# A change to a kernel

A Trainium2 kernel in Tile. Each change is traced through the code before it is run; then its result is given, and at the end why.

## The inputs

From the reference program:

~~~python
kernel_name = 'mk_hybrid_d1_jaxref_r4_ea9ce1'
~~~

The reference program's inputs, by name, type and shape:

~~~text
L0_attn_a_x: float32 [4, 1024, 512]
L0_attn_a_in_proj_w: float32 [2192, 512]
L0_attn_a_conv_w: float32 [1152, 4]
L0_attn_a_conv_b: float32 [1152]
L0_attn_a_dt_bias: float32 [16]
L0_attn_a_A_log: float32 [16]
L0_attn_a_D: float32 [16]
L0_attn_a_norm_w: float32 [1024]
L0_attn_a_out_proj_w: float32 [512, 1024]
L0_attn_b_in_proj_w: float32 [512, 2368]
L0_attn_b_conv_w: float32 [1280, 4]
L0_attn_b_conv_b: float32 [1280]
L0_attn_b_A_log: float32 [64]
L0_attn_b_D: float32 [64]
L0_attn_b_dt_bias: float32 [64]
L0_attn_b_norm_w: float32 [1024]
L0_attn_b_out_proj_w: float32 [1024, 512]
L0_ffn_in_gamma: float32 [512]
L0_ffn_in_beta: float32 [512]
L0_ffn_agg_w: float32 [512, 512]
L0_ffn_agg_b: float32 [512]
L0_ffn_pn_gamma: float32 [512]
L0_ffn_pn_beta: float32 [512]
L0_ffn_d1_w: float32 [512, 2048]
L0_ffn_d1_b: float32 [2048]
L0_ffn_d2_w: float32 [2048, 512]
L0_ffn_d2_b: float32 [512]
L0_ffn_bc_w: float32 [512, 512]
L0_ffn_bc_b: float32 [512]
L0_ffn_gate_w: float32 [512, 512]
L0_ffn_gate_b: float32 [512]
L0_ffn_out_gamma: float32 [512]
L0_ffn_out_beta: float32 [512]
~~~

## The kernel

This version passes the check below. Parts that the changes do not touch are left out, as marked.

~~~python
from contextlib import ExitStack
import concourse.bass as bass
import concourse.tile as tile
from concourse import mybir
from concourse.masks import make_identity
from concourse._compat import with_exitstack
F32 = mybir.dt.float32
BF16 = mybir.dt.bfloat16
F16 = mybir.dt.float16
AF = mybir.ActivationFunctionType
ALU = mybir.AluOpType
PSUM = bass.MemoryType.PSUM
P = 128
GC = 2
GT = GC * P
D = 512
KD = D // P
E = 1024
KE = E // P
FF = 2048
KF = FF // P
TAPS = 4
HIST = TAPS - 1
A_MIN = -200.0
A_SCALE = 2.0**-40
A_LOG_MAX = 88.0
A_ROUND = 1.5 * 2.0**15
LO_SCALE = 2.0**10
LOG_TERMS = [0.24393907, 0.21398561, 0.28620207, 0.3999871, 0.6666668, 2.0]
MASKED = -(2.0**15)
class Mixer:
    def __init__(self, name, heads, state, c_at, mup_z, mup_conv, eps, norm_after_gate):
        self.name = name
        self.heads = heads
        self.head = E // heads
        self.state = state
        self.mup_z = mup_z
        self.mup_conv = mup_conv
        self.eps = eps
        self.norm_after_gate = norm_after_gate
        self.conv = E + 2 * state
        self.tiles = self.conv // P
        self.z0 = 0
        self.h0 = E
        self.bc0 = 2 * E
        self.dt0 = E + self.conv
        self.cols = self.dt0 + heads
        self.c_tile, self.c_part = c_at
MIX_A = Mixer("a", 16, 64, (KE, 64), 1.0, 1.0, 1e-6, True)
MIX_B = Mixer("b", 64, 128, (KE + 1, 0), 0.25, 0.5, 1e-5, False)
# ... lines 51 to 88 left out
):
    nc = tc.nc
    NB, S, _ = x.shape
    NCH = S // P
    NT = NB * NCH
    const = ctx.enter_context(tc.tile_pool(name="const", bufs=1))
    xp = ctx.enter_context(tc.tile_pool(name="xp", bufs=6, reuse_waits="tile"))
    dr = ctx.enter_context(tc.tile_pool(name="dr", bufs=1, space=bass.MemoryType.DRAM))
    wts = ctx.enter_context(tc.tile_pool(name="wts", bufs=1))
    pp = ctx.enter_context(tc.tile_pool(name="pp", bufs=2, reuse_waits="tile"))
# ... lines 99 to 101 left out
    for part in ("a", "b"):
        streams.append([dr.tile([P, D], F32, tag=f"x{part}{i}", name=f"x{part}{i}") for i in range(NT)])
    streams.append([out_rows[i] for i in range(NT)])
    def load_x(src, i, name):
        t = xp.tile([P, D], F32, tag="x", name=name)
        nc.sync.dma_start(t, src[i])
        return t
    def load_big(tag, shape, src, name, parts):
        t = wts.tile(shape, F32, tag=tag, name=name)
        v = src.rearrange("(k p) n -> p k n", p=P)
        for i, (k0, k1, n0, n1) in enumerate(parts):
            eng = nc.sync if i % 2 == 0 else nc.gpsimd
            eng.dma_start(t[:, k0:k1, n0:n1], v[:, k0:k1, n0:n1])
        return t
    first_x = [load_x(x_rows, i, f"x_first{i}") for i in range(GC)]
    ident = const.tile([P, P], F32, tag="ident", name="ident")
    make_identity(nc, ident)
    ones = const.tile([P, P], F32, tag="ones", name="ones")
    nc.vector.memset(ones, 1.0)
    le = const.tile([P, P], F32, tag="le", name="le")
    nc.gpsimd.affine_select(
        out=le, in_=ones, compare_op=ALU.is_ge, fill=0.0, base=0, pattern=[[1, P]], channel_multiplier=-1
    )
    gt = const.tile([P, P], F32, tag="gt", name="gt")
    nc.gpsimd.affine_select(
        out=gt, in_=ones, compare_op=ALU.is_gt, fill=0.0, base=0, pattern=[[-1, P]], channel_multiplier=1
    )
    later = const.tile([P, P], BF16, tag="later", name="later")
    nc.vector.tensor_scalar(later, le, 1.0, -MASKED, ALU.subtract, ALU.mult)
    ident16 = const.tile([P, P], BF16, tag="ident16", name="ident16")
    nc.vector.tensor_copy(ident16, ident)
    neg_half = const.tile([P, 1], F32, tag="neg_half", name="neg_half")
    nc.vector.memset(neg_half, -0.5)
    def rsqrt(v):
        nc.gpsimd.tensor_tensor(v, v, neg_half[: v.shape[0]], ALU.pow)
    def layer_stats(pool, src, eps, tag, name, out=None):
        n = src.shape[0]
        st = pool.tile([P, 6], F32, tag=f"st_{tag}", name=f"st_{name}")
        nc.vector.bn_stats(st[:n], src)
        mv = pool.tile([P, 2], F32, tag=f"mv_{tag}", name=f"mv_{name}") if out is None else out
        nc.vector.bn_aggr(mv[:n], st[:n])
        nc.vector.tensor_scalar_add(mv[:n, 1:2], mv[:n, 1:2], eps)
        rsqrt(mv[:n, 1:2])
        return mv[:n]
    def normalize(dst, src, mv):
        nc.vector.tensor_scalar(dst, src, mv[:, 0:1], mv[:, 1:2], ALU.subtract, ALU.mult)
    def mixer(m, in_w, conv_w, conv_b, dt_bias, A_log, Dv, norm_w, out_w, src, dst, first, stats, last_step=None):
        NH, HD, N = m.heads, m.head, m.state
        HB = 4
        HT = P // HD
        HALF = NH // 2
        CT = max(HD, 32)
        CG = P // CT
        HC = CT // HD
        HW = 2 * HC - 1
        TS = NH // 16
        HP = max(NH, 32)
        LB = 4
        SH = P // N
        SW = E // SH
        NE = 2 * NH + NH // SH
        def state_at(half):
            return (slice(half * N, half * N + N), slice(0, 512)) if SH == 2 else (slice(0, N), slice(half * 512, half * 512 + 512))
        stack = ExitStack()
        with stack:
            wk = stack.enter_context(tc.tile_pool(name=f"wk_{m.name}", bufs=1, reuse_waits="tile"))
            sm = stack.enter_context(tc.tile_pool(name=f"sm_{m.name}", bufs=2, reuse_waits="tile"))
            p_mm = stack.enter_context(tc.tile_pool(name=f"mm_{m.name}", bufs=7, space=PSUM))
            p_y = stack.enter_context(tc.tile_pool(name=f"y_{m.name}", bufs=1, space=PSUM))
            dram = stack.enter_context(tc.tile_pool(name=f"cs_{m.name}", bufs=2, space=bass.MemoryType.DRAM))
            def mm(name):
                return p_mm.tile([P, 512], F32, tag="mm", name=name)
# ... lines 174 to 177 left out
            cw = wk.tile([P, m.tiles, TAPS], F32, tag="cw", name=f"cw_{m.name}")
            nc.sync.dma_start(cw, conv_w)
            cb = wk.tile([P, m.tiles], F32, tag="cb", name=f"cb_{m.name}")
            nc.sync.dma_start(cb, conv_b)
            nw = wk.tile([P, KE], F32, tag="nw", name=f"nw_{m.name}")
            nc.sync.dma_start(nw, norm_w)
            dtb = wk.tile([P, NH], F32, tag="dtb", name=f"dtb_{m.name}")
            nc.sync.dma_start(dtb, dt_bias.partition_broadcast(P))
            Ab = wk.tile([P, NH], F32, tag="Ab", name=f"Ab_{m.name}")
            nc.sync.dma_start(Ab, A_log.partition_broadcast(P))
            Dc = wk.tile([P, KE], F32, tag="Dc", name=f"Dc_{m.name}")
            d_heads = Dv.rearrange("(e h) -> h e", h=HT)
            for h in range(HT):
                nc.sync.dma_start(
                    Dc[h * HD : (h + 1) * HD, :], d_heads[h : h + 1, :].to_broadcast([HD, KE])
                )
            w_out = load_big("w2", [P, KE, D], out_w, f"w_out_{m.name}", [(0, KE, 0, D)])
            nc.vector.tensor_scalar_mul(cw, cw, 0.5 * m.mup_conv)
            nc.vector.tensor_scalar_mul(cb, cb, 0.5)
            nc.vector.tensor_scalar_min(Ab, Ab, A_LOG_MAX)
            nc.scalar.activation(Ab, Ab, AF.Exp)
            nc.vector.tensor_scalar_mul(Ab, Ab, -A_SCALE)
            for e in range(KE):
                nc.vector.tensor_scalar_mul(w_out[:, e, :], w_out[:, e, :], nw[:, e : e + 1])
            hdts = [
                wk.tile([P, NH // HC, HW, HD], F32, tag=f"hdt{i}", name=f"hdt_{m.name}_{i}") for i in range(2)
            ]
            if HC > 1:
                for t in hdts:
                    nc.gpsimd.memset(t, 0.0)
            eye = ident.rearrange("p (r w) -> p r w", w=32)
            flags = wk.tile([P, 2 * HB + 3], F32, tag="flags", name=f"flags_{m.name}")
            for i, at in enumerate(
                [slice(2 + h + 10 * lo, 7 + h + 10 * lo, 4) for lo in (0, 1) for h in range(HB)]
                + [slice(10 * lo, 10 * lo + 2) for lo in (0, 1)]
                + [slice(20, 21)]
            ):
                nc.vector.tensor_reduce(flags[:, i : i + 1], eye[:, :, at], mybir.AxisListType.XY, ALU.add)
            heads4, first2, row20 = flags[:, :HB], flags[:, 2 * HB : 2 * HB + 1], flags[:, 2 * HB + 2 :]
            nc.vector.scalar_tensor_tensor(
                heads4, flags[:, HB : 2 * HB], 1.0 / LO_SCALE, heads4, ALU.mult, ALU.add
            )
            nc.vector.scalar_tensor_tensor(
                first2, flags[:, 2 * HB + 1 : 2 * HB + 2], 1.0 / LO_SCALE, first2, ALU.mult, ALU.add
            )
            pasts, sums = [], []
            for i in range(2):
                past = wk.tile([P, TS, P], F16, tag=f"past{i}", name=f"past_{m.name}_{i}")
                nc.vector.tensor_scalar_mul(
                    past.rearrange("p t s -> p (t s)"), first2.to_broadcast([P, TS * P]), -1.0
                )
                nc.vector.tensor_scalar(past[:, :, 64:], past[:, :, 64:], row20, None, ALU.add)
                upto = wk.tile([P, TS, HB, P], F16, tag=f"upto{i}", name=f"upto_{m.name}_{i}")
                for t in range(TS):
                    nc.vector.tensor_copy(upto[:, t], heads4.unsqueeze(2).to_broadcast([P, HB, P]))
                    nc.vector.scalar_tensor_tensor(
                        upto[:, t, :, :64],
                        row20.unsqueeze(1).to_broadcast([P, HB, 64]),
                        MASKED,
                        upto[:, t, :, :64],
                        ALU.mult,
                        ALU.add,
                    )
                pasts.append(past)
                sums.append(upto)
            sign = wk.tile([P, 1], F32, tag="sign", name=f"sign_{m.name}")
            nc.vector.memset(sign, -1.0)
            nc.vector.memset(sign[HP : 2 * HP], -LO_SCALE)
            gc = 0.5 * m.mup_z
            later_on = []
            def catch_up():
                while later_on:
                    later_on.pop(0)()
            small = []
            def large(*args, **kw):
                nc.tensor.matmul(*args, **kw)
                if small:
                    small.pop(0)()
            def finish(part):
                while any(p is part for p, _ in pending):
                    small.pop(0)()
            pending = []
            def defer(part, steps, first=False):
                runs = []
                for n, step in enumerate(steps):
                    last = n == len(steps) - 1
                    if last:
                        pending.append((part, None))
                    def run(step=step, last=last):
                        step()
                        if last:
                            pending[:] = [p for p in pending if p[0] is not part]
                    runs.append(run)
                small[:] = runs + small if first else small + runs
            class Group:
                def __init__(self, b, g):
                    self.b, self.g = b, g
                    self.tag = f"{m.name}_{b}_{g}"
                    self.xs = []
                    self.early = {}
                    for c in range(GC):
                        i = b * NCH + g * GC + c
                        self.xs.append(first[i] if i < len(first) else load_x(src, i, f"x_{self.tag}_{c}"))
                    tiles = [b * NCH + g * GC + c for c in range(GC)]
                    self.steps = [] if last_step is None else [last_step(i, x) for i, x in zip(tiles, self.xs)]
            def norm(f, prev):
                tag = f.tag
                mv = sm.tile([P, GC, 3], F32, tag="mv_x", name=f"mv_{tag}")
                def measure(c):
                    st = sm.tile([P, 6], F32, tag="st_x", name=f"st_{tag}_{c}")
                    nc.vector.bn_stats(st, f.xs[c])
                    nc.vector.bn_aggr(mv[:, c, 0:2], st)
                    nc.vector.tensor_scalar_add(mv[:, c, 1:2], mv[:, c, 1:2], 1e-5)
                    rsqrt(mv[:, c, 1:2])
                if f.steps:
                    for n in range(6):
                        for c in reversed(range(GC)):
                            if 0 <= n - 2 * c < 4:
                                next(f.steps[c])
                            if n - 2 * c == 3:
                                measure(c)
# ... lines 299 to 305 left out
                for c in range(GC):
                    nc.vector.scalar_tensor_tensor(mv[:, c, 2:3], mv[:, c, 0:1], -1.0, mv[:, c, 1:2], ALU.mult, ALU.mult)
                    xn = wk.tile([P, D], F32, tag="xn", name=f"xn_{tag}_{c}", bufs=2)
                    nc.scalar.activation(xn, f.xs[c], AF.Identity, bias=mv[:, c, 2:3], scale=mv[:, c, 1:2])
                    xns.append(xn)
                yield
                yield
                if not f.steps:
                    yield
                xnT = f.xnT = wk.tile([P, KD, HIST + GT], F32, tag="xnT", name=f"xnT_{tag}", bufs=3)
# ... lines 316 to 319 left out
                def turn(c, k, tps={}):
                    if k == 0:
                        tps[c] = mm(f"tpx_{tag}_{c}")
                    nc.tensor.transpose(tps[c][:, k * P : (k + 1) * P], xns[c][:, k * P : (k + 1) * P], ident)
                    if k == KD - 1:
                        nc.scalar.copy(
                            xnT[:, :, HIST + c * P : HIST + (c + 1) * P], tps[c].rearrange("p (k t) -> p k t", k=KD)
                        )
                defer(xnT, [lambda c=c, k=k: turn(c, k) for c in range(GC) for k in range(KD)])
                yield
            def front(f, behind):
# ... lines 331 to 333 left out
                f.Bc = wk.tile([N, GT], F32, tag="Bc", name=f"Bc_{tag}", bufs=2)
                f.Cc = wk.tile([P, GT], F32, tag="Cc", name=f"Cc_{tag}", bufs=2)
                f.hs = []
                us = {}
                def convolve(j):
# ... lines 339 to 347 left out
                    u = us[j] = wk.tile([P, GT], F32, tag="u", name=f"u_{tag}_{j}", bufs=3)
# ... lines 349 to 351 left out
                    for k in range(1, TAPS):
                        nc.vector.scalar_tensor_tensor(
                            u, ps[:, k : k + GT], cw[:, j, k : k + 1], u, ALU.mult, ALU.add
                        )
                def silu(j):
                    u = us.pop(j)
                    th = wk.tile([P, GT], F32, tag="th", name=f"th_{tag}_{j}", bufs=2)
                    nc.scalar.activation(th, u, AF.Tanh)
                    if j >= KE:
                        if j == KE:
                            nc.vector.scalar_tensor_tensor(f.Bc, th[:N], 1.0, u[:N], ALU.add, ALU.mult)
                        if j == m.c_tile:
                            q = slice(m.c_part, m.c_part + N)
                            for i in range(SH):
                                nc.vector.scalar_tensor_tensor(
                                    f.Cc[i * N : i * N + N], th[q], 1.0, u[q], ALU.add, ALU.mult
                                )
                        return
                    if j % 2 == 0:
                        f.hs.append(wk.tile([P, 2, GT], F32, tag="h", name=f"h_{tag}_{j}", bufs=8))
                    nc.vector.scalar_tensor_tensor(f.hs[-1][:, j % 2, :], th, 1.0, u, ALU.add, ALU.mult)
                v = sm.tile([P, GC, NH], F32, tag="v", name=f"v_{tag}", bufs=1)
                pds = []
                def project_dt(c, k):
                    if k == 0:
                        pds.append(mm(f"pd_{tag}_{c}"))
                    nc.tensor.matmul(
                        pds[c][:, :NH],
                        xnT[:, k, HIST + c * P : HIST + (c + 1) * P],
                        w_in[:, k, m.dt0 : m.dt0 + NH],
                        start=(k == 0),
                        stop=(k == KD - 1),
                    )
                    if k == KD - 1:
                        nc.vector.tensor_add(v[:, c, :], pds[c][:, :NH], dtb)
                defer(v, [lambda c=c, k=k: project_dt(c, k) for c in range(GC) for k in range(KD)], True)
                f.zs = []
                held = []
                def gate(n):
# ... lines 391 to 403 left out
                    if q == 1:
                        tz = wk.tile([P, 512], F32, tag="t2k", name=f"tz_{tag}_{rr}", bufs=4)
                        nc.scalar.activation(tz, pz, AF.Tanh, scale=gc)
                        later_on.append(lambda: gated(pz, tz))
                def gated(pz, tz):
                    z = wk.tile([P, 2, GT], F32, tag="z", name=f"z_{tag}_{len(f.zs)}", bufs=7)
                    nc.vector.scalar_tensor_tensor(z.rearrange("p e t -> p (e t)"), tz, 1.0, pz, ALU.add, ALU.mult)
                    f.zs.append(z)
                def softplus():
                    finish(v)
                    dt = f.dt = sm.tile([P, GC, NH], F32, tag="dt", name=f"dt_{tag}")
                    nc.vector.tensor_scalar_max(dt, v, 0.0)
                    nc.vector.scalar_tensor_tensor(v, dt, -2.0, v, ALU.mult, ALU.add)
                    yield
                    exu = wk.tile([P, 512], F32, tag="t2k", name=f"exu_{tag}", bufs=4)
# ... lines 419 to 429 left out
                    for term in LOG_TERMS[1:-1]:
                        nc.vector.scalar_tensor_tensor(v, v, term, u1, ALU.add, ALU.mult)
                    nc.vector.scalar_tensor_tensor(v, v, LOG_TERMS[-1], ex, ALU.add, ALU.mult)
                    nc.vector.tensor_add(dt, dt, v)
                    yield
                    a = f.a = sm.tile([P, GC, NH], F32, tag="a", name=f"a_{tag}")
                    nc.vector.tensor_mul(a, dt, Ab.unsqueeze(1).to_broadcast([P, GC, NH]))
                    nc.vector.tensor_scalar(a, a, A_MIN * A_SCALE, 1.0 / A_SCALE, ALU.max, ALU.mult)
                    parts = wk.tile([P, 512], F32, tag="t2k", name=f"parts_{tag}", bufs=4)
                    parts = parts[:, : GC * 2 * HP].rearrange("p (c i h) -> p c i h", c=GC, i=2)
                    if HP > NH:
                        nc.gpsimd.memset(parts, 0.0)
                    hi, lo = parts[:, :, 0, :NH], parts[:, :, 1, :NH]
                    nc.vector.tensor_scalar(hi, a, A_ROUND, A_ROUND, ALU.add, ALU.subtract)
                    nc.vector.tensor_sub(lo, a, hi)
                    yield
                    yield
                    pcs = mm(f"pcs_{tag}")
                    for c in range(GC):
                        nc.tensor.matmul(
                            pcs[: 2 * HP, c * P : (c + 1) * P],
                            parts[:, c, :, :].rearrange("p i h -> p (i h)"),
                            le,
                            start=True,
                            stop=True,
                        )
                    rows = slice(0, 2 * HP)
                    ncs = wk.tile([P, 512], F32, tag="t2k", name=f"ncs_{tag}", bufs=4)
                    two = wk.tile([P, 2, GT], F16, tag="two", name=f"two_{tag}")
                    nc.scalar.activation(ncs[rows, :GT], pcs[rows, :GT], AF.Identity, scale=sign[rows])
                    nc.scalar.activation(two[rows, 0], pcs[rows, :GT], AF.Identity, scale=sign[rows])
                    nc.vector.tensor_sub(two[rows, 1], ncs[rows, :GT], two[rows, 0])
                    f.cs = dram.tile([GC, 2 * HP // 4, 2, 4, P], F16, tag="cs", name=f"csd_{tag}")
                    for c in range(GC):
                        for j in range(2):
                            nc.sync.dma_start(f.cs[c, :, j], two[rows, j, c * P : (c + 1) * P])
                    yield
                order = [*range(KE, m.tiles), *range(KE)]
                steps = [("gate", n) for n in range(2)] + [("conv", n) for n in range(3)]
                steps += [("gate", n) for n in (2, 3)] + [("conv", n) for n in range(3, len(order))]
                steps += [("gate", n) for n in range(4, 8)]
                more = norm(behind, f if behind.b == f.b else None) if behind is not None else iter(())
                soft = softplus()
                for at, (kind, n) in enumerate(steps):
                    if kind == "gate":
                        if n == 5:
# ... lines 476 to 479 left out
                    else:
                        convolve(order[n])
                        if n > 0:
                            silu(order[n - 1])
                    if at >= (4 if last_step is None else 2):
                        next(more, None)
                    if at >= 6:
                        next(soft, None)
                    yield 1.75 if kind == "gate" else 1.9
                yield 0.0
            def heads_of(ap):
                return ap.rearrange("p (h d) -> p h d", d=HD)
            def over_head(ap, parts, n):
                return ap.unsqueeze(2).to_broadcast([parts, n, HD])
            def packed(t, n):
                return t[:, n, 0::2, :]
            def lay_sums(f, c):
                k = f.b * NCH + f.g * GC + c
                past, upto = pasts[k % 2], sums[k % 2]
                upto = upto.rearrange("(r w) t h l -> r w t h l", w=32)
                for i in range(2):
                    rows = f.cs[c, i * HP // 4 : (i * HP + NH) // 4].rearrange("(t r) j h l -> t r j h l", r=4)
                    for j in range(2):
                        nc.sync.dma_start(upto[:, 10 * i + j], rows[:, :, j].rearrange("t r h l -> r t h l"))
                    for r in range(4):
                        p0 = 32 * r + 10 * i + 2
                        nc.sync.dma_start(past[p0 : p0 + 2 * HB], rows[:, r].rearrange("t j h l -> (j h) t l"))
            state = {"S": None, "tail": iter(())}
            def tail(f, c, sqs):
                i = f.b * NCH + f.g * GC + c
                tag = f"{m.name}_{i}"
                cols = slice(c * P, (c + 1) * P)
                pout = mm(f"pout_{tag}")
                ssq = mm(f"ssq_{tag}")
                for e in range(KE):
                    on = dict(start=(e == 0), stop=(e == KE - 1))
                    nc.tensor.matmul(pout, f.hs[e // 2][:, e % 2, cols], w_out[:, e, :], **on)
                    nc.tensor.matmul(ssq[:, 0:1], sqs[e // 4][:, e % 4, :], ones[:, 0:1], **on)
                po = wk.tile([P, D], F32, tag="t2k", name=f"out_{tag}", bufs=4)
                rs = sm.tile([P, 1], F32, tag="rs", name=f"rs_{tag}", bufs=1)
                def leave():
                    nc.scalar.copy(po, pout)
                    nc.vector.tensor_scalar(rs, ssq[:, 0:1], 1.0 / E, m.eps, ALU.mult, ALU.add)
                    rsqrt(rs)
                later_on.append(leave)
                yield
                nc.vector.tensor_scalar_mul(rs, rs, gc)
                nc.vector.scalar_tensor_tensor(f.xs[c], po, rs, f.xs[c], ALU.mult, ALU.add)
                later_on.append(lambda: nc.scalar.dma_start(dst[i], f.xs[c]))
                layer_stats(sm, f.xs[c], 1e-5, "g", f"g{tag}", out=stats[:, i, 0:2])
                later_on.append(
                    lambda: nc.vector.scalar_tensor_tensor(
                        stats[:, i, 2:3], stats[:, i, 0:1], -1.0, stats[:, i, 1:2], ALU.mult, ALU.mult
                    )
                )
                yield
            def prologue(f, c):
                i = f.b * NCH + f.g * GC + c
                tag = f"{m.name}_{i}"
                cols = slice(c * P, (c + 1) * P)
                hdt = hdts[i % 2]
                got = {}
                def turn(half, q):
                    if q == 0:
                        got["tp"] = mm(f"tph_{tag}_{half}")
                    tp = got["tp"]
                    nc.tensor.transpose(tp[:, q * P : (q + 1) * P], f.hs[half * 2 + q // 2][:, q % 2, cols], ident)
                    if q < 3:
                        return
                    n = slice(half * HALF // HC, (half + 1) * HALF // HC)
                    nc.vector.tensor_mul(
                        packed(hdt, n),
                        tp.rearrange("p (n u d) -> p n u d", u=HC, d=HD),
                        f.dt[:, c, half * HALF : (half + 1) * HALF]
                        .rearrange("p (n u) -> p n u", u=HC)
                        .unsqueeze(3)
                        .to_broadcast([P, HALF // HC, HC, HD]),
                    )
                    later_on.append(lambda: skip(half))
                def skip(half):
                    for e in range(4 * half, 4 * half + 4):
                        h = f.hs[e // 2][:, e % 2, cols]
                        nc.scalar.activation(h, h, AF.Identity, scale=Dc[:, e : e + 1])
                def sums_of(q):
# ... lines 564 to 566 left out
                    if q == 0:
                        nc.tensor.matmul(misc[:, :P], f.Bc[:, cols], f.Cc[:N, cols], start=True, stop=True)
                    elif q < 3:
                        nc.tensor.matmul(
                            misc[:, P + (q - 1) * NH : P + q * NH], (le, gt)[q - 1], f.a[:, c, :], start=True, stop=True
                        )
                    elif q == 3:
                        for i in range(SH):
                            nc.tensor.matmul(
                                misc[i * N : i * N + N, P + 2 * NH : P + NE],
                                ones[:, :N],
                                f.a[:, c, i * NH // SH : (i + 1) * NH // SH],
                                start=True,
                                stop=True,
                                skip_group_check=True,
                            )
                    else:
                        nc.tensor.transpose(misc[:, P + NE : P + NE + N], f.Bc[:, cols], ident[:N, :N])
                        Gm = wk.tile([P, P], F32, tag="Gm", name=f"Gm_{tag}", bufs=2)
                        nc.vector.tensor_mul(Gm, misc[:, :P], le)
                        ea = sm.tile([P, NE], F32, tag="ea", name=f"ea_{tag}", bufs=2)
                        nc.scalar.activation(ea, misc[:, P : P + NE], AF.Exp)
                        Bt = wk.tile([P, N], F32, tag="Bt", name=f"Bt_{tag}", bufs=2)
                        nc.scalar.copy(Bt, misc[:, P + NE : P + NE + N])
                        f.early[c] = Gm, ea, Bt
                return [lambda q=q: sums_of(q) for q in range(5)] + [
                    lambda half=half, q=q: turn(half, q) for half in range(2) for q in range(4)
                ]
            def chunk(f, c, following):
                ci = f.g * GC + c
                i = f.b * NCH + ci
                tag = f"{m.name}_{i}"
                cols = slice(c * P, (c + 1) * P)
                begin, end = ci == 0, ci == NCH - 1
                hs, zs, a, Bc, Cc = f.hs, f.zs, f.a, f.Bc, f.Cc
                past, upto = pasts[i % 2], sums[i % 2]
                last = state["tail"]
                hdt = hdts[i % 2]
                finish(f)
                Gm, ea, Bt = f.early[c]
                el, er, et = ea[:, :NH], ea[:, NH : 2 * NH], ea[:, 2 * NH :]
                if c + 1 < GC:
                    defer(f, prologue(f, c + 1))
                def decays(t):
                    sg = [mm(f"seg_{tag}_{t}_{r}").rearrange("p (h l) -> p h l", h=HB) for r in range(4)]
                    for r in range(4):
                        for q in range(2):
                            at = slice(64 * q, 64 * q + 64)
                            nc.tensor.matmul(
                                sg[r][at, :, at],
                                ident16[at, at],
                                later[at, at].unsqueeze(1).to_broadcast([64, HB, 64]),
                                start=True,
                                stop=False,
                                skip_group_check=True,
                            )
                    for r in range(4):
                        rows = slice(32 * r, 32 * r + 21)
                        nc.tensor.matmul(
                            sg[r], past[rows, t, :], upto[rows, t], start=False, stop=True, skip_group_check=True
                        )
                    Ls = []
                    for r0 in (0, 2):
                        L = wk.tile([P, 2, HB, P], F32, tag="L", name=f"L_{tag}_{t}_{r0}", bufs=LB)
                        for r in range(2):
                            nc.scalar.activation(L[:, r], sg[r0 + r], AF.Exp)
                        Ls.append(L)
                    return Ls
                def weigh(Ls):
                    for L in Ls:
                        Lr = L.rearrange("p r h l -> p (r h) l")
                        nc.vector.tensor_mul(Lr, Lr, Gm.unsqueeze(1).to_broadcast([P, 2 * HB, P]))
                def inner(t, Ls, half, py, started):
                    for n in range(2 * HB):
                        if CG == 4:
                            u, cg = divmod(n, CG)
                            e, r, hq = 2 * t + half, cg // 2, cg % 2 * 2 + u
                        else:
                            r, hq = divmod(n, HB)
                            e, cg, u = 4 * half + 2 * r + hq // 2, hq % 2, 0
                        h = e * HT + cg * HC + u
                        nc.tensor.matmul(
                            py[cg * CT : (cg + 1) * CT, e % 4, :],
                            hdt[:, h // HC, u : u + HC, :],
                            Ls[half][:, r, hq, :],
                            start=not started[cg],
                            stop=False,
                            skip_group_check=True,
                        )
                        started[cg] = True
                tmps = []
                def from_state():
                    pos = []
                    for half in range(2):
                        rows, hsl = state_at(half)
                        po = mm(f"po_{tag}_{half}")
                        nc.tensor.matmul(po, Cc[rows, cols], state["S"][rows, hsl], start=True, stop=True)
                        pos.append(po)
                    for half, po in enumerate(pos):
                        tmp = wk.tile([P, 512], F32, tag="yo", name=f"yo_{tag}_{half}", bufs=2)
# ... lines 667 to 670 left out
                def open_y(half):
                    py = p_y.tile([P, 4, P], F32, tag="y", name=f"py_{tag}_{half}")
                    if not begin:
                        for q in range(4):
                            nc.tensor.matmul(
                                py[:, q, :],
                                tmps[half][:, q * P : (q + 1) * P],
                                ident,
                                start=(q == 0),
                                stop=False,
                                skip_group_check=True,
                            )
                    return py, [not begin] * CG
                sqs = []
                def close_y(half, py):
                    sq = wk.tile([P, 4, P], F32, tag="sq", name=f"sq_{tag}_{half}", bufs=2)
# ... lines 687 to 698 left out
                def to_state():
# ... lines 700 to 702 left out
                    for q in range(2 // SH):
                        pst = mm(f"pst_{tag}_{q}")
                        for half in range(q, q + SH):
                            rows, hsl = state_at(half)
                            nc.tensor.matmul(
                                pst[rows],
                                Bt,
                                hdr[:, half * 512 : half * 512 + 512],
                                start=True,
                                stop=True,
                                skip_group_check=True,
                            )
                        if begin:
# ... lines 716 to 723 left out
                if not end:
                    hdr = wk.tile([P, E], F32, tag="hdr", name=f"hdr_{tag}")
                    nc.gpsimd.tensor_mul(
                        hdr.rearrange("p (n u d) -> p n u d", u=HC, d=HD),
                        packed(hdt, slice(0, NH // HC)),
                        er.rearrange("p (n u) -> p n u", u=HC).unsqueeze(3).to_broadcast([P, NH // HC, HC, HD]),
                    )
                    if begin:
                        Sp = wk.tile([P, SW], F32, tag="S", name=f"S_{tag}")
# ... lines 733 to 737 left out
                if CG == 4:
# ... lines 739 to 741 left out
                    weigh(L1)
                    py, on = open_y(0)
                    for half in range(2):
                        inner(0, L0, half, py, on)
                    L2 = decays(2)
                    yield 3.0
                    weigh(L2)
                    for half in range(2):
                        inner(1, L1, half, py, on)
                    close_y(0, py)
                    to_state()
# ... lines 753 to 755 left out
                    weigh(L3)
                    py, on = open_y(1)
                    for half in range(2):
                        inner(2, L2, half, py, on)
                    yield 2.2
                    for half in range(2):
                        inner(3, L3, half, py, on)
                    close_y(1, py)
                else:
# ... lines 765 to 768 left out
                    for half in range(2):
                        py, on = open_y(half)
                        inner(0, L0, half, py, on)
                        close_y(half, py)
                        yield 3.8
# ... lines 774 to 778 left out
            with tc.manual_schedule(
                engines={
                    mybir.EngineType.PE,
                    mybir.EngineType.DVE,
                    mybir.EngineType.Activation,
                    mybir.EngineType.Pool,
                }
            ):
# ... lines 787 to 815 left out
    def ffn(r, src, dst, stats):
        CG = P // 32
        KQ = KF // CG
        stack = ExitStack()
        with stack:
            wk = stack.enter_context(tc.tile_pool(name=f"wk_f{r}", bufs=1, reuse_waits="tile"))
            sm = stack.enter_context(tc.tile_pool(name=f"sm_f{r}", bufs=4, reuse_waits="tile"))
            sgs = [dr.tile([P, D], F32, tag=f"sg{i}", name=f"sgd_{r}_{i}") for i in range(NT)] if dst is None else None
            p_tp = stack.enter_context(tc.tile_pool(name=f"tp_f{r}", bufs=2, space=PSUM))
            p_g = stack.enter_context(tc.tile_pool(name=f"g_f{r}", bufs=2, space=PSUM))
            p_t = stack.enter_context(tc.tile_pool(name=f"t_f{r}", bufs=2, space=PSUM))
            p_c = stack.enter_context(tc.tile_pool(name=f"c_f{r}", bufs=2, space=PSUM))
            def row(src, tag, parts=P, pool=wk):
                t = pool.tile([parts, D], F32, tag=tag, name=f"{tag}_{r}", bufs=1)
                nc.gpsimd.dma_start(t, src.partition_broadcast(parts))
                return t
            def col(src, tag, n):
                t = wk.tile([P, n], F32, tag=tag, name=f"{tag}_{r}")
                nc.sync.dma_start(t, src)
                return t
            d2_rows = d2_w.rearrange("(s r) n -> s r n", s=2)
            w_d2b = wk.tile([P, KF // 2, D], F32, tag="d2b_w", name=f"d2b_w_{r}")
            w_agg = wk.tile([P, KD, D], F32, tag="aggbc", name=f"agg_{r}")
            gw = wk.tile([P, KD, D], F32, tag="gw", name=f"gw_{r}")
# ... lines 840 to 850 left out
            gam, bet, bcb = row(out_gamma, "gam", pool=pp), row(out_beta, "bet", pool=pp), row(bc_b, "bcb", NB)
            def spread(ap):
                return ap.unsqueeze(2).to_broadcast([P, ap.shape[1], NB])
            def zero_columns(tag, n):
                t = wk.tile([P, n, 32], F32, tag=tag, name=f"{tag}_{r}")
                nc.gpsimd.memset(t, 0.0)
                return t
            tnT = zero_columns("tnT", KD)
            hT = zero_columns("hT", KF)
            sums = wk.tile([P, NB], F32, tag="sums", name=f"sums_{r}")
            nc.vector.tensor_copy(sums, ident[:, 0:NB])
            for g in range(1, CG):
                nc.vector.tensor_add(sums, sums, ident[:, 32 * g : 32 * g + NB])
            def to_columns(src, n, name):
                tp = p_c.tile([P, 512], F32, tag="c", name=name)
                for k in range(n):
                    nc.tensor.transpose(
                        tp[:, k * NB : (k + 1) * NB], src[:, k * P : (k + 1) * P], ident[:NB, :NB]
                    )
                return tp[:, : n * NB].rearrange("p (k b) -> p k b", k=n)
            def bank(name):
                return p_t.tile([P, D], F32, tag="t", name=name)
            def split_project(src, weight, name):
                ps = bank(name)
                n = len(weight)
                for k in range(n // CG):
                    for g in range(CG):
                        kk = g * (n // CG) + k
                        nc.tensor.matmul(
                            ps[32 * g : 32 * (g + 1), :],
                            src[:, kk, :],
# ... lines 882 to 885 left out
                rows = wk.tile([P, D], F32, tag="rows", name=f"rows_{name}", bufs=2)
# ... lines 887 to 890 left out
            xl = wk.tile([NB, D], F32, tag="row", name=f"xl_{r}")
# ... lines 892 to 898 left out
            th = wk.tile([NB, D], F32, tag="thought", name=f"thought_{r}")
# ... lines 900 to 902 left out
            for s in range(4):
                tag = f"{r}_{s}"
                tn = wk.tile([NB, D], F32, tag="row", name=f"tn_{tag}")
# ... lines 906 to 918 left out
                hr = wk.tile([P, D], F32, tag="rows", name=f"hr_{tag}", bufs=2)
                nc.scalar.copy(hr, ps)
                tp = p_c.tile([P, 512], F32, tag="c", name=f"tph_{tag}")
# ... lines 922 to 933 left out
            def gate(i):
                tag = f"{r}_{i}"
                xi = load_x(src, i, f"x_f{tag}")
                xn = wk.tile([P, D], F32, tag="xn", name=f"xn_f{tag}", bufs=3)
                nc.scalar.activation(xn, xi, AF.Identity, bias=stats[:, i, 2:3], scale=stats[:, i, 1:2])
                tp = p_tp.tile([P, 512], F32, tag="tp", name=f"tpg_{tag}")
                for k in range(KD):
                    nc.tensor.transpose(tp[:, k * P : (k + 1) * P], xn[:, k * P : (k + 1) * P], ident)
                xnT = wk.tile([P, KD, P], F32, tag="xnT", name=f"xnT_f{tag}", bufs=2)
                nc.scalar.copy(xnT.rearrange("p k t -> p (k t)"), tp)
                ps = p_g.tile([P, 512], F32, tag="g", name=f"g_ps_{tag}")
                for k in range(KD):
                    nc.tensor.matmul(ps, xnT[:, k, :], gw[:, k, :], start=(k == 0), stop=(k == KD - 1))
                sg = wk.tile([P, D], F32, tag="sg", name=f"sg_{tag}", bufs=NT if sgs is None else 3)
# ... lines 948 to 955 left out
            w_bc = wk.tile([P, KD, D], F32, tag="aggbc", name=f"bc_{r}")
            nc.sync.dma_start(w_bc, bc_w.rearrange("(k p) n -> p k n", p=P))
            nc.vector.tensor_scalar_mul(bcb, bcb, 0.5)
            thT = wk.tile([P, KD, NB], F32, tag="thT", name=f"thT_{r}")
# ... lines 960 to 963 left out
            hb = wk.tile([NB, D], F32, tag="row", name=f"hb_{r}")
            nc.vector.scalar_tensor_tensor(hb, ps[:NB], 0.5, bcb, ALU.mult, ALU.add)
            hbd = dr.tile([NB, D], F32, tag="hb", name=f"hbd_{r}")
            nc.sync.dma_start(hbd, hb)
            hbc = {}
            def last_step(i, xi):
# ... lines 970 to 972 left out
                if b not in hbc:
                    hbc[b] = pp.tile([P, D], F32, tag="hbc", name=f"hbc_{r}_{b}")
                    nc.sync.dma_start(hbc[b], hbd[b].partition_broadcast(P))
                if sgs is not None:
                    sg = pp.tile([P, D], F32, tag="sgl", name=f"sgl_{tag}")
                    nc.sync.dma_start(sg, sgs[i])
                def steps():
                    nc.vector.scalar_tensor_tensor(sg, sg, 1.0, hbc[b], ALU.add, ALU.mult)
                    if dst is None:
                        o = pp.tile([P, D], F32, tag="o", name=f"o_{tag}", bufs=1)
                    else:
                        o = wk.tile([P, D], F32, tag="xn", name=f"o_{tag}", bufs=3)
# ... lines 985 to 1004 left out
    stats = [pp.tile([P, NT, 3], F32, tag="stats", name=f"stats_{r}") for r in range(2)]
# ... lines 1006 to 1009 left out
def _columns(v):
    return v.reshape(-1, P).T
def _taps(w):
    return w.reshape(-1, P, TAPS).transpose(1, 0, 2)
_A, _B, _F = "L0_attn_a_", "L0_attn_b_", "L0_ffn_"
_INS = [
# ... lines 1016 to 1049 left out
def kernel(**inputs):
# ... lines 1051 to 1055 left out
    for name, lay in _INS:
# ... lines 1057 to 1059 left out
        args.append(nc.dram_tensor(f"in_{name}", a.shape, mybir.dt.from_np(a.dtype), kind="ExternalInput").ap())
    shape = inputs[_A + "x"].shape
    args.append(nc.dram_tensor("out_0", shape, F32, kind="ExternalOutput").ap())
# ... lines 1063 to 1067 left out
~~~

## The check

Each version is built for the chip and then run in the instruction-level simulator with its race detector on. The run must end, and the outputs must be finite and agree with the reference within bounds. A version can fail by a data race, a semaphore race, a deadlock, NaN or inf, wrong values, a read of memory that it has not written, or a refusal by the build. The simulator fills memory that was never written with NaN and refuses most reads of bytes that still belong to an earlier tile. Tile gives a tile its slot at its first write; tiles of one tag take their slots in the order in which the code first writes them, while other ready work may be reordered; a deadlock over slots is found when the kernel is built. The race detector takes semaphore waits and drains, with what follows from them, as order. Queue order serves between TensorE's matmuls and transposes, except in the row-tile case below; on another engine it does not order a compute instruction's write after an earlier compute instruction's read, whatever the distance. It also counts as data races, when nothing orders them, two engines on one PSUM bank and 32-partition quadrant, reads included; two matmuls from different row tiles of one tiling mode into one bank and quadrant; and two Pool instructions in which different Q7 cores both read or both write the same 16 partitions, the cores being counted from each operand's start partition. A wait on an engine's compute instruction covers its earlier compute instructions. Most reads of SBUF or PSUM bytes last written under another tensor's name are refused, padding included.

## Change 1, to the kernel above

~~~diff
--- before.py
+++ after.py
@@ -5,7 +5,6 @@
 from concourse.masks import make_identity
 from concourse._compat import with_exitstack
 F32 = mybir.dt.float32
-BF16 = mybir.dt.bfloat16
 F16 = mybir.dt.float16
 AF = mybir.ActivationFunctionType
 ALU = mybir.AluOpType
@@ -27,7 +26,6 @@
 A_ROUND = 1.5 * 2.0**15
 LO_SCALE = 2.0**10
 LOG_TERMS = [0.24393907, 0.21398561, 0.28620207, 0.3999871, 0.6666668, 2.0]
-MASKED = -(2.0**15)
 class Mixer:
     def __init__(self, name, heads, state, c_at, mup_z, mup_conv, eps, norm_after_gate):
         self.name = name
@@ -126,10 +124,6 @@
     nc.gpsimd.affine_select(
         out=gt, in_=ones, compare_op=ALU.is_gt, fill=0.0, base=0, pattern=[[-1, P]], channel_multiplier=1
     )
-    later = const.tile([P, P], BF16, tag="later", name="later")
-    nc.vector.tensor_scalar(later, le, 1.0, -MASKED, ALU.subtract, ALU.mult)
-    ident16 = const.tile([P, P], BF16, tag="ident16", name="ident16")
-    nc.vector.tensor_copy(ident16, ident)
     neg_half = const.tile([P, 1], F32, tag="neg_half", name="neg_half")
     nc.vector.memset(neg_half, -0.5)
     def rsqrt(v):
@@ -206,19 +200,18 @@
                 for t in hdts:
                     nc.gpsimd.memset(t, 0.0)
             eye = ident.rearrange("p (r w) -> p r w", w=32)
-            flags = wk.tile([P, 2 * HB + 3], F32, tag="flags", name=f"flags_{m.name}")
+            flags = wk.tile([P, 2 * HB + 2], F32, tag="flags", name=f"flags_{m.name}")
             for i, at in enumerate(
                 [slice(2 + h + 10 * lo, 7 + h + 10 * lo, 4) for lo in (0, 1) for h in range(HB)]
                 + [slice(10 * lo, 10 * lo + 2) for lo in (0, 1)]
-                + [slice(20, 21)]
             ):
                 nc.vector.tensor_reduce(flags[:, i : i + 1], eye[:, :, at], mybir.AxisListType.XY, ALU.add)
-            heads4, first2, row20 = flags[:, :HB], flags[:, 2 * HB : 2 * HB + 1], flags[:, 2 * HB + 2 :]
+            heads4, first2 = flags[:, :HB], flags[:, 2 * HB : 2 * HB + 1]
             nc.vector.scalar_tensor_tensor(
                 heads4, flags[:, HB : 2 * HB], 1.0 / LO_SCALE, heads4, ALU.mult, ALU.add
             )
             nc.vector.scalar_tensor_tensor(
-                first2, flags[:, 2 * HB + 1 : 2 * HB + 2], 1.0 / LO_SCALE, first2, ALU.mult, ALU.add
+                first2, flags[:, 2 * HB + 1 :], 1.0 / LO_SCALE, first2, ALU.mult, ALU.add
             )
             pasts, sums = [], []
             for i in range(2):
@@ -226,18 +219,9 @@
                 nc.vector.tensor_scalar_mul(
                     past.rearrange("p t s -> p (t s)"), first2.to_broadcast([P, TS * P]), -1.0
                 )
-                nc.vector.tensor_scalar(past[:, :, 64:], past[:, :, 64:], row20, None, ALU.add)
                 upto = wk.tile([P, TS, HB, P], F16, tag=f"upto{i}", name=f"upto_{m.name}_{i}")
                 for t in range(TS):
                     nc.vector.tensor_copy(upto[:, t], heads4.unsqueeze(2).to_broadcast([P, HB, P]))
-                    nc.vector.scalar_tensor_tensor(
-                        upto[:, t, :, :64],
-                        row20.unsqueeze(1).to_broadcast([P, HB, 64]),
-                        MASKED,
-                        upto[:, t, :, :64],
-                        ALU.mult,
-                        ALU.add,
-                    )
                 pasts.append(past)
                 sums.append(upto)
             sign = wk.tile([P, 1], F32, tag="sign", name=f"sign_{m.name}")
@@ -610,21 +594,8 @@
                 def decays(t):
                     sg = [mm(f"seg_{tag}_{t}_{r}").rearrange("p (h l) -> p h l", h=HB) for r in range(4)]
                     for r in range(4):
-                        for q in range(2):
-                            at = slice(64 * q, 64 * q + 64)
-                            nc.tensor.matmul(
-                                sg[r][at, :, at],
-                                ident16[at, at],
-                                later[at, at].unsqueeze(1).to_broadcast([64, HB, 64]),
-                                start=True,
-                                stop=False,
-                                skip_group_check=True,
-                            )
-                    for r in range(4):
-                        rows = slice(32 * r, 32 * r + 21)
-                        nc.tensor.matmul(
-                            sg[r], past[rows, t, :], upto[rows, t], start=False, stop=True, skip_group_check=True
-                        )
+                        rows = slice(32 * r, 32 * r + 20)
+                        nc.tensor.matmul(sg[r], past[rows, t, :], upto[rows, t], start=True, stop=True)
                     Ls = []
                     for r0 in (0, 2):
                         L = wk.tile([P, 2, HB, P], F32, tag="L", name=f"L_{tag}_{t}_{r0}", bufs=LB)
@@ -635,7 +606,9 @@
                 def weigh(Ls):
                     for L in Ls:
                         Lr = L.rearrange("p r h l -> p (r h) l")
-                        nc.vector.tensor_mul(Lr, Lr, Gm.unsqueeze(1).to_broadcast([P, 2 * HB, P]))
+                        nc.vector.scalar_tensor_tensor(
+                            Lr, Lr, 1.0, Gm.unsqueeze(1).to_broadcast([P, 2 * HB, P]), ALU.min, ALU.mult
+                        )
                 def inner(t, Ls, half, py, started):
                     for n in range(2 * HB):
                         if CG == 4:
~~~

### Trace

1. The diff, in order.
 - `BF16` and `MASKED` go.
 - The const tiles `later` and `ident16` go, with the two DVE writes that fill them.
 - `flags` narrows from 2*HB+3 = 11 to 10 columns, and `slice(20, 21)` and `row20` go. The last combine reads `flags[:, 2 * HB + 1 :]`.
 - `past` loses the row-20 add, and `upto` loses the row-20 mask add.
 - `decays`: the eight 64x64 matmuls per call go. The remaining matmul per bank takes 20 rows instead of 21, with `start=True, stop=True` and no `skip_group_check`.
 - `weigh`: `tensor_mul` becomes `scalar_tensor_tensor` with `ALU.min` 1.0, then `ALU.mult` by Gm.

2. Removed names. The printed uses of `later`, `ident16`, `row20`, `MASKED` and `BF16` all stand in removed lines. Left-out lines are stated to be untouched by the change; whether one of them uses such a name cannot be seen. Within the printed code nothing dangles.

3. Do the `flags` indices still agree? HB = 4. The list has 8 head slices (i = 0..7) and 2 `first` slices (i = 8, 9), which is 10 columns for a width of 2*4+2 = 10. `heads4` is 0:4 and its low part is 4:8. `first2` is 8:9. `flags[:, 9:]` is one column, so the in-place add has [P,1] operands throughout. Every column is written by `tensor_reduce` before it is read.

4. Are rows 0..19 of each 32-row group complete?
 - `upto` rows: `upto[:, 10 * i + j]` with i, j in {0,1} fills rows 0, 1, 10 and 11 in each group by DMA. The other rows keep `heads4`, written by `tensor_copy` over all partitions.
 - `past` rows: p0 = 32r+10i+2 with 8 rows fills 2..9 and 12..19. Rows 0, 1, 10 and 11 hold `-first2`, namely -1 and -1/1024.
 - For r = 3 the rows are 96..115, inside 128. Row 20 is no longer read.
 
 `tensor_scalar_mul` and `tensor_copy` initialise all partitions, so nothing unwritten enters.

5. What does the matmul compute without the mask? For i = 0 and i = 1 the high and low sums enter. The `past` side contributes one term per source position, and the `upto` side one per target position with the opposite sign. The result is cs[l] - cs[s], for every s and l. The mask was only an addition for l < s: 64-wide diagonal blocks through `later`, and the s >= 64, l < 64 block through row 20. For l >= s the old value had a zero added, so the kept entries are unchanged.

6. PSUM accumulation. Each `sg[r]` is [P, HB, P] float32, which is 512 columns and one bank on 128 partitions. One matmul writes the whole bank. Formerly the first matmuls cleared the bits and the 21-row one accumulated; now the sole matmul sets `start=True`. By the Trainium skill's PSUM page, such a matmul clears the bits of its bank in the quadrants it writes and overwrites the data. All 128 partitions are written, so stale data is not added. The group opens and closes in one instruction, so dropping `skip_group_check` leaves no open group in that tile's bank.

7. Row tiles: do r = 0..3 meet in one bank? They use row groups at 0, 32, 64 and 96, but each writes its own `mm` tile, and four live tiles occupy four of the 7 banks. The next owner of a bank comes after the slot's release, and the ACT `Exp` reads all of `sg[r]`. That reader waits on the matmul, and the new owner waits on the reader. The same chain separates a former owner from the now-first 20-row matmul: `pout`, `pd`, `tph` and `pcs` are each read after their last write by ACT or DVE. `po`, `pst` and `misc` are partly in left-out lines; the visible part of `misc` is read by DVE and ACT after its transpose. The order and number of `mm` allocations are the same, so no slot cycle is added.

8. Overflow: how large may the exponent be for l < s? a is clamped at -200 per step, so cs[l] - cs[s] can reach 127*200 = 25400. Float16 holds the sums, at most 25600 in size; low sums of about 0.25 scaled by 1024 stay near 256. The PSUM value is finite. `AF.Exp` of a value over about 88.7 gives +inf in L. Formerly the argument was at most 25400 - 32768, negative. Thus inf can now stand in L in SBUF. No NaN arises, since no infinite operand enters the matmul.

9. Does that inf reach a consumer? `weigh` is the first reader of L: min(+inf, 1.0) = 1.0, before the product. Gm is `misc[:, :P]` times `le`, and `le` keeps l - s >= 0 with fill 0, so Gm is 0 there. 1.0 * 0 = 0, not inf * 0. For chunk parts with l >= s the true factor is at most 1 up to rounding, so the min keeps it or trims a rounding excess.

10. Is every L clamped before `inner`? The code shows `weigh(L1)`, `weigh(L2)` and `weigh(L3)`. The call for L0, and the setup of the other branch, lie in left-out lines; these are untouched, and the old version also needed `weigh` to bring in Gm. `inner` then reads finite weights. An inf in an intermediate tile is the remaining question: the check asks for finite outputs, and whether its simulator objects to an inf that is clamped is not shown.

11. Operands of the new DVE instruction. Lr is [P, 8, 128] float32, in place with identical patterns; Gm broadcasts with step 0 over 8. Both are in SBUF and start at partition 0, so the two inputs share a quadrant and the hang condition on the Trainium skill's VectorE page does not apply. The scalar is an immediate. Engine, buffers and dependencies equal those of the old `tensor_mul`; Tile orders it after the `Exp` and before the matmuls.

12. Waits and space. The removed writers of `later` and `ident16` had only the removed matmuls as printed readers. SBUF shrinks: two [P,P] bfloat16 tiles and a flags column go.

13. Weighing. Indices, initialisation, accumulation flags and bank order all close. The riskiest new access is the unmasked `Exp` whose inf is read by `weigh`; `ALU.min` with 1.0 before `ALU.mult`, with Gm zeroed by `le`, closes it for the outputs. The residual risk is an objection to inf on the way. The forecast is a pass.

Verdict before the run: it passes the check (chance of passing: 72 in 100).

### Result

The version produced NaN or inf.

~~~text
NonfiniteError: dt.float32@seg_a_0_0_0_565_set:[[512, 128], [1, 512]]_acted has 32512 nonfinite elements, 49.609375%
~~~

## Trying a fix

Step 8 found it: `seg_a_0_0_0` is `sg[0]` of the first `decays(0)`, and 32512 = 4*128*127/2 matches every l < s entry of its four heads. The message names the `_acted` output, so the bound must precede `AF.Exp`; `weigh`'s `ALU.min` comes too late.

~~~diff
--- before.py
+++ after.py
@@ -601,5 +601,6 @@
                         L = wk.tile([P, 2, HB, P], F32, tag="L", name=f"L_{tag}_{t}_{r0}", bufs=LB)
                         for r in range(2):
-                            nc.scalar.activation(L[:, r], sg[r0 + r], AF.Exp)
+                            nc.vector.tensor_scalar_min(L[:, r], sg[r0 + r], 0.0)
+                            nc.scalar.activation(L[:, r], L[:, r], AF.Exp)
                         Ls.append(L)
                     return Ls
~~~

The exponent is finite and now at most 0 before `Exp`, so no L entry overflows; `Gm` still zeroes l < s, and kept entries lose only positive rounding. No tile is added. DVE now frees each `sg` bank and writes L first, in the same code order, so slots should close. The remaining risks are an ordering effect under `manual_schedule` and a value error that the first failure hid; both look small. Chance of passing: 88 in 100.

The patched version passed the check.

The run confirms that a bound of 0.0 ahead of `AF.Exp` clears the message and that outputs agree with the reference; the patched version was not run on a chip. It cures the fault where the inf formed and keeps the change. It gives up the direct path from matmul to `Exp`, which now waits on DVE. Doing the minimum in place on `sg[r0 + r]` was another place, untested.

## Why change 1 failed

The deciding rule comes from the check's text and the message: inf on the way fails, not only inf in an output. Before the change, the added -32768 kept every l < s argument of `AF.Exp` at or below 25400 - 32768 = -7368. By the code, min(inf, 1.0) x 0 is 0, so a chip would likely give right outputs even unpatched, if the left-out lines pass L0 through `weigh`; not run.

The trace in hindsight. Step 8 reached the fault: "`AF.Exp` of a value over about 88.7 gives +inf in L". Step 10 then put it aside with "the check asks for finite outputs, and whether its simulator objects to an inf that is clamped is not shown", and step 13 forecast a pass on the clamp in `weigh`.

That narrowed the check, whose list of failures has plain "NaN or inf" beside the demand on outputs. Step 9 is sound arithmetic for the consumer but does not protect the producer. By the code a single clamped step of 200 already overflows, so one pair of neighbours suffices.

The patched version leaves the rows, flags and accumulation of steps 3, 4 and 6 as the change made them, and it passed.

To carry over. When a mask applied before an `Exp` is replaced by a clamp after it, bound the exponent on the masked side: if one unmasked entry can exceed about 88, the activation itself writes inf, and this check fails it there whatever the next instruction does.
